# A change to a kernel

A Trainium2 kernel in raw Bass. Each change is traced through the code before it is run; then its result is given, and at the end why.

## The inputs

From the reference program:

~~~python
kernel_name = 'mk_flamingo_gated_d1_seqx_r4_1186a5'
~~~

The reference program's inputs, by name, type and shape:

~~~text
x: float32 [32, 256, 256]
ctx_2048: float32 [32, 77, 512]
g_xattn: float32 [1]
g_ffn: float32 [1]
L0_xattn_Wq: float32 [256, 1024]
L0_xattn_Wkv: float32 [512, 2048]
L0_xattn_null_kv: float32 [2, 64]
L0_xattn_Wout: float32 [1024, 256]
L0_xattn_ln_scale: float32 [256]
L0_xattn_ln_bias: float32 [256]
L0_ffn_Wr: float32 [256, 32]
L0_ffn_br: float32 [32]
L0_ffn_Wg_s: float32 [256, 128]
L0_ffn_bg_s: float32 [128]
L0_ffn_Wu_s: float32 [256, 128]
L0_ffn_bu_s: float32 [128]
L0_ffn_Wd_s: float32 [128, 256]
L0_ffn_bd_s: float32 [256]
L0_ffn_Wg: float32 [32, 256, 128]
L0_ffn_bg: float32 [32, 128]
L0_ffn_Wu: float32 [32, 256, 128]
L0_ffn_bu: float32 [32, 128]
L0_ffn_Wd: float32 [32, 128, 256]
L0_ffn_bd: float32 [32, 256]
~~~

## The kernel

This version passes the check below. Parts that the changes do not touch are left out, as marked.

~~~python
from contextlib import ExitStack
import concourse.bass as bass
from concourse import mybir
F32 = mybir.dt.float32
F32R = mybir.dt.float32r
I32 = mybir.dt.int32
U32 = mybir.dt.uint32
ACT = mybir.ActivationFunctionType
ALU = mybir.AluOpType
AX = mybir.AxisListType
P = 128
B, N, D = 32, 256, 256
M, CTX = 77, 512
J = M + 1
HEADS, DH = 16, 64
INNER = HEADS * DH
PAIRS = HEADS // 2
HP = PAIRS // 2
TT = N // P
DC, CC = D // P, CTX // P
T = B * N
SCALE = DH ** -0.5
LN_EPS, OUT_EPS = 1e-5, 1e-6
ROUTED, TOPK = 32, 8
I = 128
EW = 2 * DC * I + D
PACKED = EW + 2
LOWEST = -3.0e38
PAGE = 512
PQ = PAGE // P
PAGES = T * TOPK // PAGE + ROUTED
ROW = D + ROUTED
# ... lines 33 to 43 left out
CTILES = -(-CROWS // P)
CRING = ["K00", "K01", "C4"] + [f"K0{i}" for i in range(2, PAIRS)] + [f"K1{i}" for i in range(PAIRS)] + [
    "V00", "V01", "V10", "V11", "C0", "V20", "V21", "C1", "V30", "V31", "C2", "V40", "V41", "C3"]
CBANK = 8
PIECE, STAGES = 1024, 4
COLS = PIECE // CC
CTURN = -(-len(CRING) // CBANK) * CBANK
# ... lines 51 to 72 stand in the diff
        return 1 <= b <= B
    return 0 <= b < B if name[0] in "TP" else -1 <= b < B - 1
def fills_by(b):
    return 0 if b < 0 else min(FILLS, 3 * (b + 1), 9 + 2 * (b - 2), 13 + (b - 4))
def nth(names, name, b):
    return (b + 1) * len(names) + (names.index(name) + 1)
def split_product(eng, out, left, right, start=True, stop=True):
# ... lines 80 to 82 left out
def routed(name, b):
    return (b - 2) * len(ROUTE) + ROUTE.index(name) + 1
# ... lines 85 to 95 left out
def context_phase(nc, ctx, dram, wq, wo):
    def sb(name, shape, dt=F32):
        return ctx.enter_context(nc.sbuf_tensor(name, shape, dt))
    def sem(name):
        return ctx.enter_context(nc.semaphore(name))
# ... lines 101 to 119 left out
    of_piece = PIECE // D
    pieces += [(dram["Wout"].rearrange("(c p) n -> p c n", p=P)[:, q:q + of_piece, :], [w[:, q:q + of_piece, :] for w in wo], 1.0)
               for q in range(0, PAIRS, of_piece)]
# ... lines 123 to 130 left out
    def bank(name):
        return banks[CRING.index(name) % CBANK]
    def made_in(name, g):
        return g < CGROUPS - 1 if name in ("C0", "C1", "C2", "C3") else g >= 0
    def at(names, name, g):
        return (g + 1) * len(names) + names.index(name) + 1
    def key_unit(name, g):
        return PAIRS // KPART * (g * CBLOCKS + int(name[1])) + int(name[2]) // KPART
# ... lines 139 to 141 left out
    def value_rows(unit):
        g, t = divmod(unit, CTILES)
        first, parts = t * P, []
        while first < t * P + size(t):
            batch, key = divmod(first, M)
            count = min(M - key, t * P + size(t) - first)
            parts.append((g * CG + batch, key, first - t * P, count))
            first += count
# ... lines 150 to 152 left out
    with nc.Block() as block:
        @block.sync
        def _(sp):
# ... lines 156 to 171 left out
            def step(g):
                for name in CRING:
                    if not made_in(name, g):
                        continue
                    if name[0] == "K" and int(name[2]) % KPART == KPART - 1:
                        i, unit = int(name[1]), key_unit(name, g)
                        first = int(name[2]) // KPART * KPART * 2 * J
                        sp.wait_ge(lo, at(CRING, name, g))
                        for out, tile in zip(keys_out, keys[unit % KSLOTS]):
                            sp.dma_start(out[:, g * CG + i * CBATCHES:g * CG + (i + 1) * CBATCHES, first:first + KPART * 2 * J],
                                         tile[:, :, :, :].rearrange("p b q j -> p b (q j)").bitcast(F32)).then_inc(keys_stored[unit % KSLOTS], 16)
                    elif name[0] == "V" and name[2] == "1":
                        unit = value_unit(name, g)
                        sp.wait_ge(lo, at(CRING, name, g))
# ... lines 186 to 189 left out
                    elif name[0] == "C":
                        t = int(name[1])
                        ahead = 1 if name == "C4" else 2
                        if g + ahead < CGROUPS:
                            sp.wait_ge(full, at(CRING, name, g))
# ... lines 195 to 202 left out
            for i in range(KSLOTS):
                sp.wait_ge(keys_stored[i], 32 * len(range(i, CGROUPS * CBLOCKS * (PAIRS // KPART), KSLOTS)))
# ... lines 205 to 215 left out
        def _(act):
            skip, signal = counted(CRING, hi)
            def split_high(i):
                _, dst, factor = pieces[i]
                act.wait_ge(w_loaded[i % STAGES], 16 * (i // STAGES + 1))
                act.activation(dst[0], staged(i), ACT.Copy, scale=factor).then_inc(w_hi, 1)
            def step(g):
                for name in CRING:
# ... lines 224 to 226 left out
                    act.wait_ge(full, at(CRING, name, g))
# ... lines 228 to 235 left out
                    elif name[0] == "V":
# ... lines 237 to 264 left out
        def _(dve):
# ... lines 266 to 271 left out
            def step(g):
                for name in CRING:
# ... lines 274 to 277 left out
                    dve.wait_ge(hi, at(CRING, name, g))
# ... lines 279 to 283 left out
                    elif name[0] == "K":
# ... lines 285 to 310 left out
        def _(pe):
            skip, signal = counted(CRING, full)
            def free(name, g):
                i, step = CRING.index(name) - CBANK, g
                while True:
# ... lines 316 to 319 left out
                    if i < len(CRING) and made_in(CRING[i], step):
                        pe.wait_ge(lo, at(CRING, CRING[i], step))
                        return
                    i -= CBANK
            def step(g):
                for name in CRING:
# ... lines 326 to 336 left out
                    elif name[0] == "K":
                        if name[2] == "0":
                            pe.wait_ge(lo, at(CRING, "C4", g) if i else at(CRING, "C3", g - 1))
# ... lines 340 to 359 left out
def attention_phase(nc, ctx, dram, wq, wo, opened_by, rows, kept_index, ahead):
    def sb(name, shape, dt=F32):
        return ctx.enter_context(nc.sbuf_tensor(name, shape, dt))
    def sem(name):
        return ctx.enter_context(nc.semaphore(name))
    ident = sb("ident", [P, P])
    scale_row = sb("scale_row", [P, D])
    bias_row = sb("bias_row", [P, D])
# ... lines 368 to 371 left out
    x_in = sb("x_in", [P, TT, D])
    x_res = sb("x_res", [P, TT, D])
    xn = sb("xn", [P, TT, D])
    xnT = [sb(f"xnT_{s}", [P, DC, N], F32R) for s in "hl"]
    kT = [sb(f"kT_{s}", [P, PAIRS, 2 * J], F32R) for s in "hl"]
    v_main = [sb(f"v_main{i}", [P, 2, PAIRS, P], F32R) for i in range(2)]
    v_rest = [sb(f"v_rest{i}", [P, 2, 2, HP, P], F32R) for i in range(2)]
    qT = [sb(f"qT_{s}", [P, PAIRS, N], F32R) for s in "hl"]
    outT = [sb(f"outT_{s}", [P, PAIRS, N], F32R) for s in "hl"]
    exps = [sb(f"exps{i}", [P, PAIRS, J]) for i in range(2)]
    probs = [sb(f"probs{i}", [P, PAIRS * J]) for i in range(2)]
    minus_max = [sb(f"minus_max{u}", [P, PAIRS]) for u in range(UNITS)]
    row_sum = [sb(f"row_sum{u}", [P, PAIRS]) for u in range(UNITS)]
    row_inv = [sb(f"row_inv{u}", [P, PAIRS]) for u in range(UNITS)]
# ... lines 386 to 393 left out
    z = sb("z", [P, TT, D])
    x1 = [sb(f"x1_{i}", [P, TT, D]) for i in range(2)]
# ... lines 396 to 400 left out
    bias_rows = sb("bias_rows", [3 * ROUTED, D])
    shared_row = sb("shared_row", [1, D])
    shared_row_split = [sb(f"shared_row_{s}", [1, D], F32R) for s in "hl"]
    before = sb("before", [P, P], F32R)
# ... lines 405 to 407 left out
    logits = sb("logits", [P, TT, ROUTED])
    exp_logits = sb("exp_logits", [P, TT, ROUTED])
    divisor = sb("divisor", [P, TT, ROUTED])
    affinity = sb("affinity", [P, TT, ROUTED])
    picked = sb("picked", [P, TT, ROUTED])
    top = sb("top", [P, TT, TOPK])
    without_top = sb("without_top", [P, TT, ROUTED])
    mask = sb("mask", [P, TT, ROUTED], F32R)
    total = sb("total", [P, TT])
# ... lines 417 to 422 left out
    placed = sb("placed", [P, TT, ROUTED])
    next_end = sb("next_end", [P, ROUTED])
    opened = sb("opened", [P, ROUTED])
    page = [sb(f"page{i}", [P, ROUTED]) for i in range(2)]
    moved = sb("moved", [P, ROUTED])
# ... lines 428 to 432 left out
    top_key = sb("top_key", [P, TT, TOPK])
# ... lines 434 to 436 left out
    ring = [ctx.enter_context(nc.psum_tensor(f"ring{i}", [P, 512], F32)) for i in range(NBANK)]
# ... lines 438 to 444 left out
    weights_stored, scattered = ([sem(f"{n}{i}") for i in range(BUFFERS)] for n in ("weights_stored", "scattered"))
    x2_stored = sem("x2_stored")
    route_made, routing_set, blank_made = sem("route_made"), sem("routing_set"), sem("blank_made")
# ... lines 448 to 450 left out
    router_hi, router_lo, exp_logits_done = sem("router_hi"), sem("router_lo"), sem("exp_logits_done")
    ring_full, ring_hi, ring_lo = sem("ring_full"), sem("ring_hi"), sem("ring_lo")
    sim_full, max_done, exp_done = sem("sim_full"), sem("max_done"), sem("exp_done")
    inv_done, probs_ready = sem("inv_done"), sem("probs_ready")
    stats_done, aggregated, var_done, eps_done, rstd_done, shift_done, applied = (
        [sem(f"{n}{i}") for i in range(3)] for n in ("stats_done", "aggregated", "var_done", "eps_done", "rstd_done", "shift_done", "applied"))
    biased, scaled, summed = sem("biased"), sem("scaled"), sem("summed")
    x_tiles = dram["x"].rearrange("b (t p) d -> b p t d", p=P)
    x1_tiles = dram["x1"].rearrange("(b t p) d -> b p t d", t=TT, p=P)
    x2_cols = [dram[f"x2T_{s}"].rearrange("c p n -> p c n") for s in "hl"]
    weight_tiles = dram["weights"].rearrange("(b t p) e -> b p t e", t=TT, p=P)
    def main_values(batch, part, pair):
        return v_main[batch % 2][:, part, pair, :]
    def rest_values(batch, part, half, pair):
        return v_rest[batch % 2][0:PAIRS * REST, part, half, pair, :]
# ... lines 466 to 472 stand in the diff
        ps = bank(name)
        by_two = ps[:, :].rearrange("p (c n) -> p c n", c=2)
        if name in ("X", "N2"):
            return by_two, [t[:, :, :] for t in (xnT if name == "X" else x2T)]
        if name in ("T1b", "T3b"):
            return ps[0:PAIRS * REST, 0:N], [t[0:PAIRS * REST, HP, :] for t in pT]
# ... lines 479 to 484 left out
        q = HP * int(name[2]) + 2 * "ab".index(name[3])
        return by_two, [t[:, q:q + 2, :] for t in outT]
    with nc.Block() as block:
        @block.sync
        def _(sp):
# ... lines 490 to 492 left out
            def load_values(batch):
                by_pair = dram["values"][batch].rearrange("m (a s d) -> m a s d", s=2, d=DH)
                by_head = dram["values"][batch].rearrange("m (a h d) -> m a h d", h=PAIRS, d=DH)
# ... lines 496 to 500 left out
                for head in range(PAIRS):
# ... lines 502 to 504 left out
            def fill_pages(b, i):
# ... lines 506 to 512 left out
                first = (FLIGHT * fills_by(b - 1) + i * pages) * PAGE
                sp.dma_start(dram["pages"][first:first + pages * PAGE, :].rearrange("(a p q) f -> p a q f", p=P, q=PQ),
# ... lines 515 to 519 left out
            sp.dma_start(scale_row[:, :], dram["ln_scale"].unsqueeze(0).broadcast_to([P, D])).then_inc(const_loaded, 16)
            sp.dma_start(bias_row[:, :], dram["ln_bias"].unsqueeze(0).broadcast_to([P, D])).then_inc(const_loaded, 16)
# ... lines 522 to 534 left out
            def step(b, par, h):
# ... lines 536 to 540 left out
                if 0 <= b <= B - 1:
                    if b > 0:
                        sp.wait_ge(biased, b)
                    sp.dma_start(x_res[:, :, :], x_tiles[b]).then_inc(res_loaded, 16)
                fill_pages(b, 0)
                if -1 <= b <= B - 2:
# ... lines 547 to 553 left out
                    elif b >= 1:
                        sp.wait_ge(ring_full, nth(RING, "PV1b", b - 1))
                    load_values(b + 1)
                fill_pages(b, 1)
                if 0 <= b <= B - 2:
                    sp.wait_ge(sim_full, UNITS * (b + 1))
                    load_keys(b + 1)
                if 2 <= b <= B + 1:
                    sp.wait_ge(ring_lo, nth(EVICTED, "N2", b))
# ... lines 563 to 565 left out
                if 1 <= b <= B:
                    sp.wait_ge(summed, b)
                    sp.dma_start(x1_tiles[b - 1], x1[1 - par][:, :, :]).then_inc(x1_stored[1 - par], 16)
                fill_pages(b, 3)
                if 2 <= b <= B + 1:
                    sp.wait_ge(route_made, routed("weight", b))
                    sp.dma_start(weight_tiles[b - 2], buffer(b - 2)[:, :, D:ROW]).then_inc(weights_stored[(b - 2) % BUFFERS], 16)
# ... lines 573 to 576 left out
            for i in range(BUFFERS):
                sp.wait_ge(weights_stored[i], 16 * len(range(i, B, BUFFERS)))
                sp.wait_ge(scattered[i], 16 * TT * TOPK * len(range(i, B - 2, BUFFERS)))
# ... lines 580 to 588 left out
        def _(pool):
# ... lines 590 to 603 left out
            def prepare_routing():
# ... lines 605 to 615 left out
                pool.memset(page[1][:, :], -1.0).then_inc(routing_set, 1)
# ... lines 617 to 623 left out
            def scatter(b, picks):
                batch = b - 3
                for k in picks:
                    at = batch * TT * TOPK + k
                    pool.indirect_dma_start(dram["pages"], bass.IndirectOffsetOnAxis(ap=kept_index[:, at:at + 1].bitcast(U32), axis=0),
                                            buffer(batch)[:, k // TOPK, :], None).then_inc(scattered[batch % BUFFERS], 16)
            def step(b, par, h):
                scatters = 3 <= b <= B
                if 1 <= b <= B:
                    pool.wait_ge(res_loaded, 16 * b)
                    if b == 1:
                        pool.wait_ge(rows_ready, 2)
                    if b >= 3:
                        pool.wait_ge(x1_stored[1 - par], 16 * (h - 1 + par))
                        pool.wait_ge(applied[2], b - 2)
                    pool.tensor_tensor(x1[1 - par][:, :, :], x_res[:, :, :], bias_row[:, :].unsqueeze(1).broadcast_to([P, TT, D]),
                                       ALU.add).then_inc(biased, 1)
                if scatters:
# ... lines 642 to 652 stand in the diff
                                       ALU.mult).then_inc(scaled, 1)
# ... lines 654 to 662 stand in the diff
                    prepare()
                if b == -1:
                    prepare_routing()
                if scatters:
                    scatter(b, range(13, 16))
            iterations(step)
        @block.scalar
        def _(act):
            skip, signal = counted(EVICTED, ring_hi)
            def prepare():
                act.wait_ge(const_loaded, 96)
# ... lines 674 to 687 stand in the diff
                act.wait_ge(ring_full, nth(RING, name, b))
                if name == "N2" and b >= 3:
                    act.wait_ge(x2_stored, 32 * (b - 2))
                src, dst = destination(name)
                signal(act.activation(dst[0], src, ACT.Copy))
            def apply(i, out, src, batch):
                act.wait_ge(shift_done[i], batch + 1)
                for t in range(TT):
                    last = act.activation(out[:, t, :], src(t), ACT.Identity, bias=shift[i][:, t:t + 1], scale=rstd[i][:, t:t + 1])
                last.then_inc(applied[i], 1)
            def step(b, par, h):
                here = 0 <= b <= B - 1
# ... lines 700 to 704 left out
                if b == B + 1:
                    act.wait_ge(shared_gated, 1)
                    act.activation(ahead["shared_split"][0][:, :], shared[:, :], ACT.Copy).then_inc(shared_hi, 1)
                    act.wait_ge(stack_cleared, 1)
                    act.activation(ahead["bias_stack"][0:3 * ROUTED, :], bias_rows[:, :], ACT.Copy).then_inc(shared_hi, 1)
                    act.activation(shared_row_split[0][:, :], shared_row[:, :], ACT.Copy).then_inc(shared_hi, 1)
                if -1 <= b <= B - 2:
# ... lines 712 to 721 stand in the diff
                if b < -1:
                    return
                for name in EVICTED:
# ... lines 725 to 740 stand in the diff
            skip, signal = counted(EVICTED, ring_lo)
            def prepare():
                dve.wait_ge(gate_ready, 2)
                for row in (scale_row, bias_row):
                    dve.tensor_scalar(row[:, :], row[:, :], gate[:, 1:2], None, ALU.mult).then_inc(rows_ready, 1)
                dve.wait_ge(router_hi, 1)
                dve.tensor_tensor(router_w[:, :, 1, :], router[:, :, :], router_w[:, :, 0, :].bitcast(F32), ALU.subtract).then_inc(router_lo, 1)
            def maximum(u, b):
                dve.wait_ge(sim_full, UNITS * b + u + 1)
                dve.tensor_reduce(minus_max[u][:, :].rearrange("p (a h) -> p a h", a=2), scores(u), AX.X,
                                  ALU.max, negate=True).then_inc(max_done, 1)
            def normalise(u, b):
                n = UNITS * b + u
                dve.wait_ge(exp_done, n + 1)
                dve.reciprocal(row_inv[u][:, :], row_sum[u][:, :]).then_inc(inv_done, 1)
                dve.wait_ge(inv_done, n + 1)
                if n >= 2:
                    before_b, before_u = divmod(n - 2, UNITS)
                    dve.wait_ge(ring_full, nth(RING, "T1b" if before_u < 2 else "T3b", before_b))
                e, inv = exps[u % 2], row_inv[u][:, :].unsqueeze(2)
                main = probs[u % 2][:, 0:PAIRS * DH].rearrange("p (h j) -> p h j", j=DH)
                rest = probs[u % 2][:, PAIRS * DH:PAIRS * J].rearrange("p (h j) -> p h j", j=REST)
                dve.tensor_tensor(main, e[:, :, 0:DH], inv.broadcast_to([P, PAIRS, DH]), ALU.mult)
                dve.tensor_tensor(rest, e[:, :, DH:J], inv.broadcast_to([P, PAIRS, REST]), ALU.mult).then_inc(probs_ready, 1)
# ... lines 765 to 771 left out
                for t in range(TT):
                    last = dve.bn_aggr(mean_var[i][:, t, :], stats[i][:, t, :])
                last.then_inc(aggregated[i], 1)
                dve.wait_ge(aggregated[i], batch + 1)
                dve.tensor_scalar(minus_mean[i][:, :], mean_var[i][:, :, 0], -1.0, None, ALU.mult).then_inc(var_done[i], 1)
            def each_tile(row):
                return row[:, :].unsqueeze(1).broadcast_to([P, TT, ROUTED])
# ... lines 779 to 785 stand in the diff
                    parts = bank("L")[:, 0:2 * TT * ROUTED].rearrange("p (t a e) -> p a t e", t=TT, a=2)
                    dve.tensor_tensor(logits[:, :, :], parts[:, 0], router_bias[:, :].unsqueeze(1).broadcast_to([P, TT, ROUTED]),
                                      ALU.add).then_inc(route_made, 1)
                    made_by("biased", b)
                    dve.tensor_tensor(logits[:, :, :], parts[:, 1], logits[:, :, :], ALU.add).then_inc(route_made, 1)
                elif gap == "top":
                    made_by("logits", b)
                    for t in range(TT):
                        last = dve.max(top[:, t, :], logits[:, t, :])
                    last.then_inc(route_made, 1)
                elif gap == "mask":
                    made_by("top", b)
                    for t in range(TT):
                        last = dve.match_replace(without_top[:, t, :], top[:, t, :], logits[:, t, :], LOWEST)
                    last.then_inc(route_made, 1)
                    made_by("without_top", b)
                    dve.tensor_tensor(mask[:, :, :], logits[:, :, :], without_top[:, :, :], ALU.not_equal).then_inc(route_made, 1)
                elif gap == "affinity":
                    dve.wait_ge(exp_logits_done, b - 1)
                    dve.tensor_scalar(divisor[:, :, :], exp_logits[:, :, :], 1.0, None, ALU.add).then_inc(route_made, 1)
                    made_by("divisor", b)
                    dve.reciprocal(affinity[:, :, :], divisor[:, :, :]).then_inc(route_made, 1)
                    made_by("affinity", b)
                    dve.tensor_tensor(picked[:, :, :], affinity[:, :, :], mask[:, :, :].bitcast(F32), ALU.mult).then_inc(route_made, 1)
                elif gap == "placed":
                    made_by("picked", b)
                    dve.tensor_reduce(total[:, :], picked[:, :, :], AX.X, ALU.add).then_inc(route_made, 1)
                    if b == 2:
                        dve.wait_ge(routing_set, 8)
                    dve.wait_ge(ring_full, nth(RING, "R", b))
                    dve.tensor_tensor(placed[:, :, :], bank("R")[:, 0:TT * ROUTED].rearrange("p (t e) -> p t e", t=TT),
                                      each_tile(cursor), ALU.add).then_inc(route_made, 1)
                    dve.tensor_tensor(next_end[:, :], bank("R")[:, TT * ROUTED:(TT + 1) * ROUTED], cursor[:, :],
                                      ALU.add).then_inc(route_made, 1)
                elif gap == "opened":
                    made_by("total", b)
                    dve.tensor_scalar(total_safe[:, :], total[:, :], 1e-9, None, ALU.add).then_inc(route_made, 1)
                    made_by("next_end", b)
                    dve.tensor_tensor(opened[:, :], next_end[:, :], page_end[:, :], ALU.is_gt).then_inc(route_made, 1)
                    dve.tensor_tensor(over[:, :, :], placed[:, :, :], each_tile(page_end), ALU.is_ge).then_inc(route_made, 1)
                elif gap == "page":
                    made_by("opened", b)
                    dve.tensor_tensor_scan(page[par][:, :], ones[:, :], opened[:, :], page[1 - par][:, ROUTED - 1:ROUTED],
                                           ALU.mult, ALU.add).then_inc(route_made, 1)
                    dve.reciprocal(total_inv[:, :], total_safe[:, :]).then_inc(route_made, 1)
                elif gap == "moved":
                    made_by("page", b)
                    dve.scalar_tensor_tensor(out=moved[:, :], in0=page[par][:, :], scalar=float(PAGE), in1=page_end[:, :],
                                             op0=ALU.mult, op1=ALU.subtract).then_inc(route_made, 1)
                    dve.scalar_tensor_tensor(out=opened_by[:, (b - 2) * ROUTED:(b - 1) * ROUTED], in0=page[par][:, :], scalar=1.0,
                                             in1=opened[:, :], op0=ALU.add, op1=ALU.mult).then_inc(route_made, 1)
                    made_by("moved", b)
                    dve.tensor_tensor(page_shift[:, :], moved[:, :], opened[:, :], ALU.mult).then_inc(route_made, 1)
                elif gap == "slot":
                    made_by("page_shift", b)
                    dve.tensor_tensor(over_shift[:, :, :], over[:, :, :], each_tile(page_shift), ALU.mult).then_inc(route_made, 1)
                    dve.tensor_tensor(cursor[:, :], next_end[:, :], page_shift[:, :], ALU.add).then_inc(route_made, 1)
                    dve.scalar_tensor_tensor(out=grown[:, :], in0=opened[:, :], scalar=float(PAGE), in1=page_shift[:, :],
                                             op0=ALU.mult, op1=ALU.add).then_inc(route_made, 1)
                    made_by("over_shift", b)
                    dve.tensor_tensor(slot[:, :, :], placed[:, :, :], over_shift[:, :, :], ALU.add).then_inc(route_made, 1)
                    dve.tensor_scalar(scaled_inv[:, :], total_inv[:, :], gate2[:, 1:2], None, ALU.mult).then_inc(route_made, 1)
                elif gap == "key":
                    made_by("slot", b)
                    dve.scalar_tensor_tensor(out=key[:, :, :], in0=slot[:, :, :], scalar=1.0, in1=mask[:, :, :].bitcast(F32),
                                             op0=ALU.add, op1=ALU.mult).then_inc(route_made, 1)
                    dve.tensor_tensor(page_end[:, :], page_end[:, :], grown[:, :], ALU.add).then_inc(route_made, 1)
# ... lines 853 to 855 left out
                    last.then_inc(route_made, 1)
                elif gap == "weight":
                    if b - 2 >= BUFFERS:
                        dve.wait_ge(weights_stored[(b - 2) % BUFFERS], 16 * ((b - 2) // BUFFERS))
                    made_by("scaled_inv", b)
                    dve.tensor_tensor(buffer(b - 2)[:, :, D:ROW], picked[:, :, :],
                                      scaled_inv[:, :].unsqueeze(2).broadcast_to([P, TT, ROUTED]), ALU.mult).then_inc(route_made, 1)
                    made_by("top_key", b)
                    dve.tensor_scalar(kept_index[:, (b - 2) * TT * TOPK:(b - 1) * TT * TOPK].rearrange("p (t k) -> p t k", t=TT),
                                      top_key[:, :, :], -1.0, None, ALU.add).then_inc(route_made, 1)
            def low(name, b):
                if not runs(name, b):
                    return skip()
                dve.wait_ge(ring_hi, nth(EVICTED, name, b))
                src, dst = destination(name)
                signal(dve.tensor_tensor(dst[1], src, dst[0].bitcast(F32), ALU.subtract))
            def step(b, par, h):
                here, routes = 0 <= b <= B - 1, 2 <= b <= B + 1
# ... lines 874 to 886 left out
                                      ahead["shared_split"][0][:, :].bitcast(F32), ALU.subtract)
                    low_rows = slice(2 * ROUTED, 3 * ROUTED)
                    dve.tensor_tensor(ahead["bias_stack"][low_rows, :], bias_rows[low_rows, :],
                                      ahead["bias_stack"][low_rows, :].bitcast(F32), ALU.subtract)
                    dve.tensor_tensor(shared_row_split[1][:, :], shared_row[:, :], shared_row_split[0][:, :].bitcast(F32),
                                      ALU.subtract).then_inc(shared_row_ready, 1)
                if here:
# ... lines 894 to 920 stand in the diff
                    if name == "Q3" and b <= B - 3:
                        dve.wait_ge(x_loaded, 16 * (b + 3))
                        statistics(0, lambda t: x_in[:, t, :], b + 2)
                if b == -2:
                    dve.wait_ge(x_loaded, 16)
                    statistics(0, lambda t: x_in[:, t, :], 0)
            iterations(step)
        @block.tensor
        def _(pe):
            skip, signal = counted(RING, ring_full)
            def similarity(u, b):
                n = UNITS * b + u
                pe.wait_ge(ring_lo, nth(EVICTED, "Q3", b - 1))
                pe.wait_ge(keys_loaded, 32 * (b + 1))
                if n >= 2:
                    pe.wait_ge(exp_done, n - 1)
                tt, half = u % 2, u // 2
                for i in range(HP):
                    pair = half * HP + i
                    last = split_product(pe, sim[u % 2][:, i // 2, (i % 2) * 2 * J:(i % 2 + 1) * 2 * J],
                                         [t[:, pair, tt * P:(tt + 1) * P] for t in qT], [t[:, pair, :] for t in kT])
                last.then_inc(sim_full, 1)
            def accumulate(out, products):
                for k, (left, right) in enumerate(products):
# ... lines 945 to 955 stand in the diff
                        elif held == "L":
                            pe.wait_ge(route_made, routed("logits", at))
                        elif held == "R":
                            pe.wait_ge(route_made, routed("next_end", at))
                        else:
# ... lines 961 to 967 stand in the diff
                if name != "Ob":
                    free(name, b)
                ps = bank(name)
                if name == "X":
                    pe.wait_ge(applied[0], b + 2)
                    for c in range(DC):
                        for t in range(TT):
                            last = pe.transpose(ps[:, c * N + t * P:c * N + (t + 1) * P], xn[:, t, c * P:(c + 1) * P], ident[:, :])
                elif name in ("T1b", "T3b"):
                    first = int(name[1]) - 1
                    pe.wait_ge(probs_ready, UNITS * b + first + 2)
                    for tt in range(TT):
                        last = pe.transpose(ps[0:PAIRS * REST, tt * P:(tt + 1) * P], probs[tt][:, PAIRS * DH:PAIRS * J], ident[:, :])
                elif name[0] == "T":
                    u = int(name[1])
                    pe.wait_ge(probs_ready, UNITS * b + u + 1)
                    for i in range(HP):
                        last = pe.transpose(ps[:, i * P:(i + 1) * P], probs[u % 2][:, i * P:(i + 1) * P], ident[:, :])
                elif name[0] == "Q":
                    pe.wait_ge(ring_lo, nth(EVICTED, "X", b))
# ... lines 988 to 991 left out
                elif name[0] == "P":
                    half = int(name[2])
                    pe.wait_ge(values_loaded[par], 16 * (2 + PAIRS) * (h + 1))
                    pe.wait_ge(ring_lo, nth(EVICTED, f"T{2 * half + 1}b", b))
                    for i in range(2):
                        pair = 2 * "ab".index(name[3]) + i
                        last = accumulate(ps[:, i * N:(i + 1) * N],
                                          [([main_values(b, part, HP * half + pair) for part in range(2)], [t[:, pair, :] for t in pT]),
                                           ([rest_values(b, part, half, pair) for part in range(2)], [t[0:PAIRS * REST, HP, :] for t in pT])])
                elif name[0] == "O":
                    pe.wait_ge(ring_lo, nth(EVICTED, "PV1b", b - 1))
                    t = "ab".index(name[1])
                    last = accumulate(ps[:, t * D:(t + 1) * D],
                                      [([o[:, q, t * P:(t + 1) * P] for o in outT], [w[:, q, :] for w in wo]) for q in range(PAIRS)])
                elif name == "L":
                    if b == 2:
                        pe.wait_ge(router_lo, 1)
                    pe.wait_ge(ring_lo, nth(EVICTED, "N2", b))
# ... lines 1010 to 1017 left out
                elif name == "R":
                    if b == 2:
                        pe.wait_ge(routing_set, 8)
                    pe.wait_ge(route_made, routed("mask", b))
                    pe.matmul(ps[:, 0:ROUTED], before[:, :], mask[:, 0, :], start=True, stop=True)
                    pe.matmul(ps[:, ROUTED:2 * ROUTED], every[:, :], mask[:, 0, :], start=True, stop=False)
                    pe.matmul(ps[:, ROUTED:2 * ROUTED], before[:, :], mask[:, 1, :], start=False, stop=True)
                    pe.matmul(ps[:, 2 * ROUTED:3 * ROUTED], every[:, :], mask[:, 0, :], start=True, stop=False)
                    last = pe.matmul(ps[:, 2 * ROUTED:3 * ROUTED], every[:, :], mask[:, 1, :], start=False, stop=True)
                else:
                    pe.wait_ge(applied[2], b - 1)
                    for c in range(DC):
                        for t in range(TT):
                            last = pe.transpose(ps[:, c * N + t * P:c * N + (t + 1) * P], buffer(b - 2)[:, t, c * P:(c + 1) * P], ident[:, :])
                signal(last)
            pe.wait_ge(made, 2)
            def step(b, par, h):
                here = 0 <= b <= B - 1
                if here:
                    similarity(0, b)
                    similarity(1, b)
                for name in RING if b >= -1 else ():
                    output(name, b, par, h)
                    if name == "Oa" and here:
# ... lines 1042 to 1044 left out
def expert_phase(nc, ctx, dram, opened_by, rows, kept_index, ahead):
    def sb(name, shape, dt=F32):
        return ctx.enter_context(nc.sbuf_tensor(name, shape, dt))
    def sem(name):
        return ctx.enter_context(nc.semaphore(name))
# ... lines 1050 to 1067 left out
    y = [sb(f"y{i}", [P, PQ, D]) for i in range(DEPTH)]
    pick = sb("pick", [P, PQ, ROUTED])
    row_weight = [sb(f"row_weight{i}", [P, PQ]) for i in range(DEPTH)]
    parts = [sb(f"parts{i}", [P, TOPK + 1, D]) for i in range(TT)]
    out_rows = [sb(f"out_rows{i}", [P, D]) for i in range(TT)]
    xps = ctx.enter_context(nc.psum_tensor("xps", [P, DC, PAGE], F32))
    gu = [[ctx.enter_context(nc.psum_tensor(f"{n}{i}", [P, PAGE], F32)) for n in ("gate_ps", "up_ps")] for i in range(2)]
    yps = ctx.enter_context(nc.psum_tensor("yps", [P, PQ, D], F32))
    made, table_set, owner_found, owner_spread, owner_full, owner_ready = (
        sem(n) for n in ("made2", "table_set", "owner_found", "owner_spread", "owner_full", "owner_ready"))
    weights_spread, hit_made, scattered = sem("weights_spread"), sem("hit_made"), sem("last_scattered")
# ... lines 1079 to 1086 left out
    act_out, dve_out, picked, row_ready = sem("act_out"), sem("dve_out"), sem("picked"), sem("row_ready")
# ... lines 1088 to 1094 left out
    x1_tiles = dram["x1"].rearrange("(n q p) d -> n p q d", q=PQ, p=P)
# ... lines 1096 to 1127 left out
    with nc.Block() as block:
        @block.sync
        def _(sp):
# ... lines 1131 to 1163 left out
            def load_dense(batch, t):
                if not is_zero(batch):
                    sp.wait_ge(combined[t], batch)
                sp.dma_start(parts[t][:, TOPK, :], dense_rows[batch, t]).then_inc(dense_loaded[t], 16)
# ... lines 1168 to 1170 left out
            def step(turn, s, batch=None):
# ... lines 1172 to 1176 left out
                if exists(turn, s, 3) and n + 3 >= DENSE:
                    if n + 3 == DENSE:
                        sp.wait_ge(owner_ready, 2)
                        sp.wait_ge(scattered, 16 * 2 * TT * TOPK)
# ... lines 1181 to 1191 left out
                elif s == 3:
# ... lines 1193 to 1213 left out
        def _(pool):
# ... lines 1215 to 1220 left out
            for par in range(2):
                for t in range(TT):
                    for k in range(TOPK):
                        at = ((B - 2 + par) * TT + t) * TOPK + k
                        pool.indirect_dma_start(dram["pages"], bass.IndirectOffsetOnAxis(ap=kept_index[:, at:at + 1].bitcast(U32), axis=0),
                                                rows[(B - 2 + par) % BUFFERS][:, t, :], None).then_inc(scattered, 16)
            for batch in range(B):
# ... lines 1228 to 1231 left out
                for t in range(TT):
                    if batch:
                        pool.wait_ge(combined[t], batch)
                    for k in range(TOPK):
                        at = (batch * TT + t) * TOPK + k
                        pool.indirect_dma_start(parts[t][:, k, :], None, done,
                                                bass.IndirectOffsetOnAxis(ap=kept_index[:, at:at + 1].bitcast(U32), axis=0)).then_inc(parts_loaded[t], 16)
        @block.scalar
        def _(act):
# ... lines 1241 to 1256 left out
            def evict(turn, s):
# ... lines 1258 to 1260 left out
                for q in range(PQ):
                    if q % 2 == 0:
                        act.wait_ge(down_full, 2 * m + 1 + q // 2)
                    last = act.activation(y[s][:, q, :], yps[:, q, :], ACT.Copy, scale=row_weight[s][:, q:q + 1])
# ... lines 1265 to 1289 left out
        def _(dve):
# ... lines 1291 to 1319 left out
            def weigh(turn, s):
                j = page_of(turn, s)
                dve.wait_ge(rows_loaded[s], 16 * (turn - first_turn + 1))
                dve.scalar_tensor_tensor(out=pick[:, :, :], in0=expert_no[:, :].unsqueeze(1).broadcast_to([P, PQ, ROUTED]),
                                         scalar=owner[:, bass.ds(j, 1)], in1=xin[s][:, :, D:ROW],
                                         op0=ALU.is_equal, op1=ALU.mult).then_inc(picked, 1)
                dve.wait_ge(picked, j + 1)
                dve.tensor_reduce(row_weight[s][:, :], pick[:, :, :], AX.X, ALU.add).then_inc(row_ready, 1)
            def sum_half(batch, t):
                dve.wait_ge(parts_loaded[t], 16 * TOPK * (batch + 1))
                dve.tensor_tensor(parts[t][:, 0:4, :], parts[t][:, 0:4, :], parts[t][:, 4:8, :], ALU.add).then_inc(half_summed[t], 1)
            def sum_rest(batch, t):
# ... lines 1332 to 1339 left out
                dve.tensor_tensor(out_rows[t][:, :], parts[t][:, 0, :], parts[t][:, TOPK, :], ALU.add).then_inc(combined[t], 1)
            def combine(batch, s):
                if s >= 2:
                    (sum_half if s == 2 else sum_rest)(batch, 0)
                elif not is_zero(batch):
# ... lines 1345 to 1378 left out
            for i in range(2):
# ... lines 1380 to 1387 left out
                dve.tensor_reduce(owner_sum[:, i:i + 1], hit[:, :], AX.X, ALU.add).then_inc(owner_found, 1)
# ... lines 1389 to 1469 left out
def layer(nc, dram):
    with ExitStack() as across:
        def sb(name, shape, dt=F32):
            return across.enter_context(nc.sbuf_tensor(name, shape, dt))
        opened_by = sb("opened_by", [P, B * ROUTED])
        rows = [sb(f"rows{i}", [P, TT, ROW]) for i in range(BUFFERS)]
        kept_index = sb("kept_index", [P, B * TT * TOPK], I32)
        ahead = {"shared_split": [sb(f"shared_{s}", [P, EW], F32R) for s in "hl"],
                 "shared_bias": sb("shared_bias", [P, 2]),
                 "bias_stack": sb("bias_stack", [P, D], F32R)}
        with ExitStack() as weights:
            wq = [weights.enter_context(nc.sbuf_tensor(f"wq_{s}", [P, DC, INNER], F32R)) for s in "hl"]
            wo = [weights.enter_context(nc.sbuf_tensor(f"wo_{s}", [P, PAIRS, D], F32R)) for s in "hl"]
# ... lines 1483 to 1491 left out
def kernel(**inputs):
# ... lines 1493 to 1502 left out
    for name, array in arrays.items():
        dram[name[3:]] = nc.dram_tensor(name, array.shape, F32, kind="ExternalInput").ap()
    dram["out"] = nc.dram_tensor("out_dram", (B, N, D), F32, kind="ExternalOutput").ap()
    dram["x1"] = nc.dram_tensor("x1_dram", (T, D), F32, kind="Internal").ap()
    for part in "hl":
        dram[f"keys_{part}"] = nc.dram_tensor(f"keys_{part}_dram", (B, P, PAIRS * 2 * J), F32, kind="Internal").ap()
        dram[f"x2T_{part}"] = nc.dram_tensor(f"x2T_{part}_dram", (DC, P, T), F32, kind="Internal").ap()
    dram["values"] = nc.dram_tensor("values_dram", (B, J, 2 * INNER), F32, kind="Internal").ap()
    dram["weights"] = nc.dram_tensor("weights_dram", (T, ROUTED), F32, kind="Internal").ap()
    dram["pages"] = nc.dram_tensor("pages_dram", (PAGES * PAGE, ROW), F32, kind="Internal").ap()
    dram["dense"] = nc.dram_tensor("dense_dram", (T, D), F32, kind="Internal").ap()
    dram["results"] = nc.dram_tensor("results_dram", (PAGES * PAGE, D), F32, kind="Internal").ap()
    layer(nc, dram)
    return run_bass_kernel_spmd(nc, [arrays], core_ids=[0]).results[0]["out_dram"]
~~~

## The check

Each version is built for the chip and then run in the instruction-level simulator with its race detector on. The run must end, and the outputs must be finite and agree with the reference within bounds. A version can fail by a data race, a semaphore race, a deadlock, NaN or inf, wrong values, a read of memory that it has not written, or a refusal by the build. The simulator fills memory that was never written with NaN and refuses most reads of bytes that still belong to an earlier tile.

## Change 1, to the kernel above

~~~diff
--- before.py
+++ after.py
@@ -51,22 +51,22 @@
 KPART = 2
 KSLOTS = 3
 VSLOTS = 2
-RING = ["X", "N2", "Oa", "T0a", "T1a", "T1b", "Ob", "L", "Q0", "Q1", "-0", "PV0a", "PV0b", "R", "T2a", "T3a",
-        "Q2", "T3b", "Q3", "-1", "PV1a", "PV1b", "-2", "-3"]
+RING = ["X", "N2", "Oa", "T0a", "Ob", "T1a", "L", "Q0", "T1b", "Q1", "PV0a", "PV0b", "R", "T2a", "T3a", "Q2", "T3b", "Q3",
+        "PV1a", "PV1b"]
+BANK = {"X": 1, "N2": 2, "Oa": 3, "T0a": 0, "Ob": 3, "T1a": 1, "L": 2, "Q0": 0, "T1b": 1, "Q1": 2, "PV0a": 1, "PV0b": 0, "R": 3,
+        "T2a": 2, "T3a": 1, "Q2": 0, "T3b": 3, "Q3": 2, "PV1a": 1, "PV1b": 0}
 NBANK = 4
-EVICTED = [n for n in RING if n[0] not in "OLR-"]
+EVICTED = [n for n in RING if n[0] not in "OLR"]
 UNITS = 2 * TT
 REST = J - DH
 BUFFERS = 3
 FLIGHT = 4
-ROUTE_AFTER = {"Q1": ["mask"], "PV0a": ["affinity"], "PV0b": ["placed"], "T3a": ["opened"], "T3b": ["page", "moved"],
+ROUTE_AFTER = {"T1a": ["logits", "top", "mask"], "PV0b": ["placed"], "T3a": ["affinity", "opened"], "T3b": ["page", "moved"],
                "Q3": ["slot"], "PV1a": ["key"], "PV1b": ["weight"]}
-ROUTE = ["biased", "logits", "top", "without_top", "mask", "divisor", "affinity", "picked", "total", "placed", "next_end",
+ROUTE = ["biased", "logits", "top", "without_top", "mask", "placed", "next_end", "divisor", "affinity", "picked", "total",
          "total_safe", "opened", "over", "page", "total_inv", "moved", "owner", "page_shift", "over_shift", "cursor", "grown",
          "slot", "scaled_inv", "key", "page_end", "top_key", "weight", "kept"]
 def runs(name, b):
-    if name[0] == "-":
-        return False
     if name in ("N2", "L", "R"):
         return 2 <= b <= B + 1
     if name[0] == "O":
@@ -466,7 +466,7 @@
     def buffer(batch):
         return rows[batch % BUFFERS]
     def bank(name):
-        return ring[RING.index(name) % NBANK]
+        return ring[BANK[name]]
     def scores(u):
         return sim[u % 2][:, :, 0:4 * J].rearrange("p a (h j) -> p a h j", j=J)
     def destination(name):
@@ -642,11 +642,11 @@
                     pool.wait_ge(route_made, routed("kept", b - 1))
                     for i in range(FLIGHT):
                         pool.wait_ge(filled[i], 16 * b)
-                    scatter(b, range(0, 10))
+                    scatter(b, range(0, 8))
                 if 1 <= b <= B:
                     make_rstd(1, b - 1)
                 if scatters:
-                    scatter(b, range(10, 11))
+                    scatter(b, range(8, 9))
                 if 1 <= b <= B:
                     pool.wait_ge(applied[1], b)
                     pool.tensor_tensor(z[:, :, :], z[:, :, :], scale_row[:, :].unsqueeze(1).broadcast_to([P, TT, D]),
@@ -654,9 +654,11 @@
                     pool.wait_ge(scaled, b)
                     pool.tensor_tensor(x1[1 - par][:, :, :], x1[1 - par][:, :, :], z[:, :, :], ALU.add).then_inc(summed, 1)
                 if scatters:
-                    scatter(b, range(11, 13))
+                    scatter(b, range(9, 12))
                 if 1 <= b <= B:
                     make_rstd(2, b - 1)
+                if scatters:
+                    scatter(b, range(12, 13))
                 if b <= B - 3:
                     make_rstd(0, b + 2)
                 if b == -2:
@@ -674,14 +676,16 @@
                 act.activation(gate[:, 1:2], gate[:, 0:1], ACT.Tanh).then_inc(gate_ready, 1)
                 act.activation(gate2[:, 1:2], gate2[:, 0:1], ACT.Tanh).then_inc(gate_ready, 1)
                 act.activation(router_w[:, :, 0, :], router[:, :, :], ACT.Copy).then_inc(router_hi, 1)
-            def exp(u, b):
-                act.wait_ge(max_done, UNITS * b + u + 1)
-                if UNITS * b + u >= 2:
-                    act.wait_ge(probs_ready, UNITS * b + u - 1)
-                for h in range(PAIRS):
+            def exp(u, b, first=0, end=PAIRS):
+                if first == 0:
+                    act.wait_ge(max_done, UNITS * b + u + 1)
+                    if UNITS * b + u >= 2:
+                        act.wait_ge(probs_ready, UNITS * b + u - 1)
+                for h in range(first, end):
                     last = act.activation(exps[u % 2][:, h, :], scores(u)[:, h // 4, h % 4, :], ACT.Exp,
                                           bias=minus_max[u][:, h:h + 1], accum_out=row_sum[u][:, h:h + 1])
-                last.then_inc(exp_done, 1)
+                if end == PAIRS:
+                    last.then_inc(exp_done, 1)
             def high(name, b):
                 if not runs(name, b):
                     return skip()
@@ -712,10 +716,6 @@
                     if b >= 0:
                         act.wait_ge(ring_full, nth(RING, "X", b - 1))
                     apply(0, xn, lambda t: x_in[:, t, :], b + 1)
-                if 2 <= b <= B + 1:
-                    if b - 2 >= BUFFERS:
-                        act.wait_ge(scattered[(b - 2) % BUFFERS], 16 * TT * TOPK * ((b - 2) // BUFFERS))
-                    apply(2, buffer(b - 2)[:, :, 0:D], lambda t: x1[par][:, t, :], b - 2)
                 if here:
                     exp(0, b)
                     exp(1, b)
@@ -725,16 +725,22 @@
                     high(name, b)
                     if name == "N2" and here:
                         exp(2, b)
-                    if name == "T1b" and here:
-                        exp(3, b)
-                    if name == "Q0" and 1 <= b <= B:
+                    if name == "T0a" and here:
+                        exp(3, b, 0, PAIRS // 2)
+                    if name == "T1a" and here:
+                        exp(3, b, PAIRS // 2, PAIRS)
+                    if name == "Q1" and 2 <= b <= B + 1:
+                        act.wait_ge(route_made, routed("logits", b))
+                        act.activation(exp_logits[:, :, :], logits[:, :, :], ACT.Exp, scale=-1.0).then_inc(exp_logits_done, 1)
+                    if name == "Q1" and 1 <= b <= B:
                         act.wait_ge(ring_full, nth(RING, "Ob", b))
                         if b >= 2:
                             act.wait_ge(summed, b - 1)
                         apply(1, z, lambda t: bank("Ob")[:, t * D:(t + 1) * D], b - 1)
-                    if name == "Q1" and 2 <= b <= B + 1:
-                        act.wait_ge(route_made, routed("logits", b))
-                        act.activation(exp_logits[:, :, :], logits[:, :, :], ACT.Exp, scale=-1.0).then_inc(exp_logits_done, 1)
+                    if name == "Q3" and 1 <= b <= B:
+                        if b - 1 >= BUFFERS:
+                            act.wait_ge(scattered[(b - 1) % BUFFERS], 16 * TT * TOPK * ((b - 1) // BUFFERS))
+                        apply(2, buffer(b - 1)[:, :, 0:D], lambda t: x1[1 - par][:, t, :], b - 1)
             iterations(step)
         @block.vector
         def _(dve):
@@ -779,7 +785,7 @@
             def made_by(step, b):
                 dve.wait_ge(route_made, routed(step, b))
             def route(gap, b, par, h):
-                if gap == "L":
+                if gap == "logits":
                     dve.wait_ge(ring_full, nth(RING, "L", b))
                     if b >= 3:
                         dve.wait_ge(exp_logits_done, b - 2)
@@ -894,27 +900,21 @@
                     maximum(0, b)
                     maximum(1, b)
                     normalise(0, b)
+                    maximum(2, b)
                     normalise(1, b)
+                    maximum(3, b)
                 for name in EVICTED if b >= -1 else ():
                     low(name, b)
-                    if name == "X" and here:
-                        maximum(2, b)
-                    if name == "N2" and here:
-                        maximum(3, b)
-                    if name == "T1b" and 1 <= b <= B:
+                    if name == "T0a" and 1 <= b <= B:
                         dve.wait_ge(ring_full, nth(RING, "Ob", b))
                         statistics(1, lambda t: bank("Ob")[:, t * D:(t + 1) * D], b - 1)
-                    if name == "T1b" and routes:
-                        route("L", b, par, h)
-                    if name == "T1b" and here:
-                        normalise(2, b)
-                    if name == "T1b" and routes:
-                        route("top", b, par, h)
-                    if name == "Q0" and here:
-                        normalise(3, b)
                     if name in ROUTE_AFTER and routes:
                         for part in ROUTE_AFTER[name]:
                             route(part, b, par, h)
+                    if name == "T1b" and here:
+                        normalise(2, b)
+                    if name == "PV0a" and here:
+                        normalise(3, b)
                     if name == "T3a" and 1 <= b <= B:
                         dve.wait_ge(summed, b)
                         statistics(2, lambda t: x1[1 - par][:, t, :], b - 1)
@@ -945,11 +945,11 @@
                     last = split_product(pe, out, left, right, start=k == 0, stop=k == len(products) - 1)
                 return last
             def free(name, b):
-                i, at = RING.index(name) - NBANK, b
+                i, at = RING.index(name) - 1, b
                 while at >= -1:
                     if i < 0:
                         i, at = i + len(RING), at - 1
-                    elif runs(RING[i], at):
+                    elif BANK[RING[i]] == BANK[name] and runs(RING[i], at):
                         held = RING[i]
                         if held[0] == "O":
                             pe.wait_ge(applied[1], at)
@@ -961,7 +961,7 @@
                             pe.wait_ge(ring_lo, nth(EVICTED, held, at))
                         return
                     else:
-                        i -= NBANK
+                        i -= 1
             def output(name, b, par, h):
                 if not runs(name, b):
                     return skip()
~~~

### Trace

1. The diff, hunk by hunk.
 - Constants: `RING` is reordered to 20 names without the "-" fillers, `BANK` fixes the PSUM bank per name, `EVICTED` follows, and `ROUTE_AFTER` and `ROUTE` change. These touch `ring_full`, `ring_hi`, `ring_lo` and `route_made` targets.
 - `bank`: `ring[BANK[name]]`.
 - Pool: scatter ranges become 0:8, 8:9, 9:12, 12:13 and the old 13:16. One piece moves behind `make_rstd(2, ...)`.
 - ACT `exp`: it can run in halves, touching `exps`, `row_sum`, `exp_done`.
 - ACT step: `apply(2)` moves from the head of step b (batch b-2) to after Q3 (batch b-1). `exp(3)` is split after T0a and T1a. `exp_logits` and `apply(1)` both follow Q1.
 - DVE `route`: gap "L" is renamed "logits".
 - DVE step: `maximum(2)` and `maximum(3)` move ahead of the eviction loop. `statistics(1)` follows T0a, and `normalise(2)` and `normalise(3)` follow T1b and PV0a.
 - PE `free`: it walks back by one name and compares `BANK`.

2. Banks. Bank 0 holds T0a, Q0, PV0b, Q2, PV1b. Bank 1 holds X, T1a, T1b, PV0a, T3a, PV1a. Bank 2 holds N2, L, Q1, T2a, Q3. Bank 3 holds Oa, Ob, R, T3b. That makes 20 names, each once, all below `NBANK = 4`. `free` finds the latest earlier running holder: X(b) waits for PV1a(b-1) low, Q1(b) for `routed("logits", b)`, R(b) for `applied[1]` at b, T3b(b) for `next_end`. At b=33, N2 passes over the names that do not run and reaches L(32), and R reaches R(32). Ob skips `free`, but it shares bank 3 with the Oa just written, in other columns, with Oa's group already finished. No bank is reused early.

3. Scatter ranges: 0..7, 8, 9..11, 12, 13..15. That is 16 picks, each once, matching `16 * TT * TOPK` per batch. Closed.

4. `apply(2)` for batch b-1 at step b. Does it overwrite `buffer(b-1)` while batch b-4 is still being scattered? `act.wait_ge(scattered[(b - 1) % BUFFERS], 16 * TT * TOPK * ((b - 1) // BUFFERS))` at b=4 asks slot 0 for 256, which are batch 0's scatters, issued at Pool step 3. At b=32 it asks slot 1 for 10 batches (1, 4, ..., 28), the last issued at step 31. N2(b) needs `applied[2]` at b-1, given at ACT step b-1. The x1 tile is `x1[1 - par]`, which Pool writes for that batch. Pool's rewrite at b waits `applied[2], b - 2`, covering batch b-3. The order holds.

5. The attention head on DVE: `maximum(0)`, `maximum(1)`, `normalise(0)`, `maximum(2)`, `normalise(1)`, `maximum(3)`, all before low X. Can `maximum(2, b)` wait on something behind it? It needs `sim_full` 4b+3. The call after Oa is in left-out lines; if it is `similarity(2)` and `similarity(3)`, they need `exp_done` 4b+1 and 4b+2, from ACT `exp(0)` and `exp(1)`, which need only the two earlier maxima and the previous step's probabilities. PE reaches Oa through X, N2 and Oa, whose waits concern step b-1 or ACT's `apply(0)`. No cycle shows.

6. Split `exp(3)`. The first half waits `max_done` 4b+4 and `probs_ready` 4b+2 (`normalise(1)`, already issued by DVE). The second half follows on the same engine, and `exp_done` rises only when `end == PAIRS`. `normalise(3)` waits 4b+4 and T1b(b). T1b is already evicted by then, and PE reaches T2a and T3a later, so this closes.

7. `statistics(1)` after T0a waits for Ob(b). PE issues Ob right after T0a, with needs met at b-1. `apply(1)` after Q1 therefore gets its statistics. `exp_logits` after Q1 waits for `logits` at b, which DVE produces after low T1a. Closed.

8. The route order. `ROUTE` has 29 names: biased 0, logits 1, top 2, without_top 3, mask 4, placed 5, next_end 6, divisor 7, affinity 8, picked 9, total 10. The target is `(b - 2) * len(ROUTE) + ROUTE.index(name) + 1`. `ROUTE_AFTER` issues "logits", "top", "mask" after T1a, "placed" after PV0b, then "affinity" and "opened" after T3a.
 At b=2, T1a gives biased, logits, top, without_top, mask: `route_made` = 5. Nothing was added earlier, because `routes` begins at b=2.
 L on PE waits only `router_lo` and N2 low, so this part finishes.

9. DVE comes to "placed" after low PV0b(2). Does the body match the new list? The list puts `placed` and `next_end` directly behind `mask` and moves `total` behind `picked`. The body, however, lies in an unchanged region: the hunk at 779 renames only the gap "L", and the next hunk starts at 894 with the same offset of +6. Its first lines are still:
 `made_by("picked", b)`
 `dve.tensor_reduce(total[:, :], picked[:, :, :], AX.X, ALU.add).then_inc(route_made, 1)`.
 So DVE waits for `route_made >= 0 * 29 + 9 + 1 = 10` while the semaphore stands at 5.

10. Who could supply the missing five? Every printed increment of `route_made` is in DVE's `route`. `divisor`, `affinity` and `picked` belong to gap "affinity", now run after T3a, which stands behind the stopped wait in DVE's own stream. In the old list "affinity" ran after PV0a, ahead of "placed". Pool, ACT, PE and SP only wait on the semaphore in the printed lines. The Trainium skill states that the VectorE queue is strict FIFO, so a later gap cannot pass the wait.

11. What follows: `next_end` never arrives, so PE stops at T3b(2), whose `free` finds R in bank 3. DVE's low T2a never runs, and `statistics(2)` never runs, so ACT's `apply(2)` and Pool's `make_rstd(2, 1)` starve.

12. Does another fault come sooner? Steps -2 to 1 run no route gap, and nothing found in steps 2 to 7 fails in them. The order of the remaining gaps is never reached. No tile grows and no operand changes its kind.

13. Weighing: the self-wait of step 9 is certain on every schedule, at b=2 after PV0b. The list was reordered for a "placed" body that no longer needs `picked`, but the body still opens with that wait. The forecast is a hang, with DVE held at 5 of 10 on `route_made`.

Verdict before the run: it deadlocks (chance of passing: 2 in 100).

### Result

The version deadlocked.

~~~text
DeadlockException: Deadlock detected!
simulate(): machine quiescent with 18 timeline(s) still parked — deadlock:
  core 0 I-14351: parked on SemWait { wait: SyncWait { sync_type: semaphore, id: 146, ant_name: Some("route_made"), wait_mode: sem_ge_imm, wait_value: Some(7), wait_reg: None }, receive_overhead_ns: 12 }
  core 0 I-2642: parked on SemWait { wait: SyncWait { sync_type: semaphore, id: 146, ant_name: Some("route_made"), wait_mode: sem_ge_imm, wait_value: Some(28), wait_reg: None }, receive_overhead_ns: 0 }
  core 0 I-3706: parked on SemWait { wait: SyncWait { sync_type: semaphore, id: 178, ant_name: Some("var_done2"), wait_mode: sem_ge_imm, wait_value: Some(2), wait_reg: None }, receive_overhead_ns: 35 }
  core 0 I-6319: parked on SemWait { wait: SyncWait { sync_type: semaphore, id: 162, ant_name: Some("ring_full"), wait_mode: sem_ge_imm, wait_value: Some(77), wait_reg: None }, receive_overhead_ns: 8 }
[cut]
~~~

## Trying a fix

Step 9 of the trace found this fault: "placed" opens on `picked`, count 10, with `route_made` at 5. In the printed part of the message, 7 is PE's `next_end` wait and 28 SP's `weight` wait; `var_done2` at 2 is likely Pool's. The `total` reduction must join gap "affinity", where `ROUTE` counts it.

~~~diff
--- before.py
+++ after.py
@@ -814,7 +814,7 @@
                     made_by("affinity", b)
                     dve.tensor_tensor(picked[:, :, :], affinity[:, :, :], mask[:, :, :].bitcast(F32), ALU.mult).then_inc(route_made, 1)
-                elif gap == "placed":
                     made_by("picked", b)
                     dve.tensor_reduce(total[:, :], picked[:, :, :], AX.X, ALU.add).then_inc(route_made, 1)
+                elif gap == "placed":
                     if b == 2:
                         dve.wait_ge(routing_set, 8)
~~~

After `mask` at 5, "placed" adds 6 and 7, and "affinity" adds 8 to 11, so every name matches its place in `ROUTE` and the total stays 29. `total_safe` still waits for `total`. No operand or allocation changes. The remaining risk is a race or a second wait in the later gaps or in the moved `apply(2)`, which the hang hid; the printed waits appear to cover both. Chance of passing: 88 in 100.

The patched version passed the check.

The run confirms that with the `total` reduction in gap "affinity" the wait is met and the version passes, the moved `apply(2)` included; it was not run on a chip. The patch cures the fault and keeps the new order of the gaps. "placed" no longer waits for `picked`. The other waits of `route` agree with `ROUTE` in the printed lines, so no other place there needs mending.

## Why change 1 failed

The rule: a wait is met only by increments that do not stand behind it in the same in-order engine. Here the missing increments are DVE's own. The Trainium skill, on its PSUM page, gives VectorE a strict FIFO queue, and its hang page lists unsatisfiable semaphore waits, so a chip would be harmed too. Before the change "affinity" ran after PV0a, ahead of "placed", and the same wait was met.

The trace in hindsight. The forecast was right, and steps 9 and 10 decided it. Step 9 slips in one clause: the new list does not move `total` behind `picked`, since it stood there in the old list too. What changes is that `divisor` to `total` now come after `next_end`.

Step 11 is loose in one place: it lets ACT's `apply(2)` starve for want of `statistics(2)`. ACT likely stops sooner, at `high("T3b", 2)`, on `ring_full` 77, because PE never makes T3b.

Step 5 rested on left-out lines after Oa. The stop at b=2 shows that the earlier steps ran, and the patched version passes with those lines kept.

To carry over. When a change reorders stages that wait on one counting semaphore within a single in-order engine, check every wait in each stage body against the new order, not only the index list. A wait that needs an increment from a later stage of the same engine hangs.
